# A change to a kernel

A Trainium2 kernel in raw Bass. Each change is traced through the code before it is run; then its result is given, and at the end why.

## The inputs

From the reference program:

~~~python
kernel_name = 'mk_adj_resnorm_d2_adj_256_8a5bd3'
~~~

The reference program's inputs, by name, type and shape:

~~~text
x: float32 [8, 2048, 256]
adj: int32 [2048, 2048]
L0_gnn_Wq: float32 [256, 256]
L0_gnn_bq: float32 [256]
L0_gnn_Wk: float32 [256, 256]
L0_gnn_bk: float32 [256]
L0_gnn_Wv: float32 [256, 256]
L0_gnn_bv: float32 [256]
L0_gnn_Wo: float32 [256, 256]
L0_gnn_bo: float32 [256]
L0_gnn_gamma: float32 [256]
L0_gnn_beta: float32 [256]
L1_gnn_W: float32 [256, 256]
L1_gnn_a: float32 [512, 1]
~~~

## The kernel

This version passes the check below. Parts that the changes do not touch are left out, as marked.

~~~python
from contextlib import ExitStack
import concourse.bass as bass
from concourse import mybir
ALU = mybir.AluOpType
ACT = mybir.ActivationFunctionType
F32 = mybir.dt.float32
BF16 = mybir.dt.bfloat16
I32 = mybir.dt.int32
I8 = mybir.dt.int8
P = 128
HEADS = 4
CLIP = 10.0
EPS = 1e-5
ALPHA = 0.2
BIG = 1.0e38
CW = 512
RING = 4
SEG = 256
def layer0(nc, x, xT, adjT, wqT, wkT, wvT, woT, bq, bk, bv, bo, gamma, beta, x1):
    B, N, F = x.shape
    KB = F // P
    DH = F // HEADS
    PAIRS = HEADS // 2
    JB = N // P
    NC = N // CW
    T = CW // P
    STEPS = NC * JB
    HALF = P // 2
    QUAD = P // HEADS
# ... lines 30 to 49 left out
    def count(b, per, n=0):
        i, s = b
        return i * per + (s * per + n)
    def batch_of(d, b):
        return d[b[0] + b[1]] if b[1] else d[b[0]]
    def following(b):
        return b[0], b[1] + 1
    def back(b, n, per):
        return (b, n) if n >= 0 else ((b[0], b[1] - 1), n + per)
    def use_number(b, n, more):
        skipped = 0 if more else sum(other < n for other in NEXT)
        return count(b, PRJ, FIRST + order.index(n) - skipped)
    def use_at(b, n, more):
        if n in uses:
            return b, uses[n]
        return (following(b), NEXT[n]) if more and n in NEXT else None
# ... lines 66 to 75 left out
    with ExitStack() as ctx:
        def sb(name, shape, dt=F32):
            return ctx.enter_context(nc.sbuf_tensor(name, shape, dt))
        def sem(name):
            return ctx.enter_context(nc.semaphore(name))
        clip_hi = sb("clip_hi", [P, JB, N], I8)
        x_cols = sb("x_cols", [P, KB, N])
        k_cols = sb("k_cols", [P, PAIRS, N])
        v_rows = sb("v_rows", [P, JB, F])
        q_cols = sb("q_cols", [P, 2, PAIRS, CW])
        probs = sb("probs", [P, RING, HEADS, CW])
        psums = sb("psums", [P, 2, HEADS, CW])
        inv_den = sb("inv_den", [P, 2, CW])
        seg_ctx = sb("seg_ctx", [P, 2, HALVES, CW])
        ctx_t = sb("ctx_t", [P, 2, HALVES, CW])
        x_rows = sb("x_rows", [P, 2, T, F])
        res = sb("res", [P, 2, T, F])
        wq = sb("wq", [P, KB, F])
        wk = sb("wk", [P, KB, F])
        wv = sb("wv", [P, KB, F])
        wo = sb("wo", [P, KB, F])
# ... lines 97 to 114 left out
        sc_ps = ctx.enter_context(nc.psum_tensor("sc_ps", [P, PAIRS, 2, CW], F32))
        ctx_ps = ctx.enter_context(nc.psum_tensor("ctx_ps", [P, HALVES, CW], F32))
        den_ps = ctx.enter_context(nc.psum_tensor("den_ps", [P, CW], F32))
        prj_ps = ctx.enter_context(nc.psum_tensor("prj_ps", [P, CW], F32))
        s_w = sem("weights_loaded")
# ... lines 120 to 157 left out
        adj_v = adjT.rearrange("(q a p) (c i) -> c q p a i", p=P, a=4, i=CW)
        block = ctx.enter_context(nc.Block())
        @block.sync
        def _(sp):
            for w, d in ((wk, wkT), (wv, wvT), (wq, wqT), (wo, woT)):
                sp.dma_start(w[:, :, :], d.rearrange("(k p) o -> p k o", p=P)).then_inc(s_w, 16)
            sp.dma_start(x_cols[:, :, :], xT[0].rearrange("(k p) n -> p k n", p=P)).then_inc(s_xT, 16)
            for i in range(NC * 4):
                if i >= 4:
                    sp.wait_ge(s_flag, 2 * (i - 3))
                sp.dma_start(stage[:, i % 4, :].rearrange("p (a i) -> p a i", a=4),
                             adj_v[i // 4, i % 4]).then_inc(s_adj[i % 4], 16)
            def load_rows(b, c):
                sp.wait_ge(s_xfree, count(b, NC, c + 1))
                sp.dma_start(x_rows[:, c % 2, :, :], batch_of(x, b)[c * CW:(c + 1) * CW, :]
                             .rearrange("(t p) f -> p t f", p=P)).then_inc(s_x[c % 2], 16)
            def store_x1(b, c):
                sp.wait_ge(s_n[1], count(b, NC * T, (c + 1) * T))
                sp.dma_start(batch_of(x1, b)[c * CW:(c + 1) * CW, :].rearrange("(t p) f -> p t f", p=P),
                             res[:, c % 2, :, :]).then_inc(s_x1[c % 2], 16)
            def chunk(b, c, prev, more):
# ... lines 179 to 181 left out
                if c == 2 and more:
                    sp.wait_ge(s_prj, use_number(b, LAST_Q, more) + 1)
                    sp.dma_start(x_cols[:, :, :], batch_of(xT, following(b))
                                 .rearrange("(k p) n -> p k n", p=P)).then_inc(s_xT, 16)
            def tail(b):
                store_x1(b, NC - 2)
                store_x1(b, NC - 1)
                for s in s_x1:
                    sp.wait_ge(s, 16 + 16 * B * NC // 2)
            run(sp, lambda: None, chunk, tail)
        @block.gpsimd
        def _(pool):
# ... lines 194 to 202 left out
            def inverse_deviation(b, c, which):
                pool.wait_ge(s_ag[which], count(b, NC * T, T * (c + 1)))
                pool.tensor_tensor(var_eps[:, which, :], mv[:, which, :, 1], eps_t[:, :], ALU.add)\
# ... lines 206 to 209 left out
                pool.tensor_tensor(less_mean[:, which, :], zeros[:, :], mv[:, which, :, 0], ALU.subtract)\
                    .then_inc(s_pw[which], 1)
                pool.wait_ge(s_pw[which], count(b, 2 * NC, 2 * (c + 1)))
                pool.tensor_tensor(nmr[:, which, :], less_mean[:, which, :], rstd[:, which, :], ALU.mult)\
                    .then_inc(s_rs[which], 1)
            def sum_segment(b, q):
                pool.wait_ge(s_den, count(b, SEGS, q + 1))
                for p in range(PAIRS):
                    pair = slice(2 * p, 2 * p + 2)
                    pool.wait_ge(s_exp, count(b, PAIRS * STEPS, PAIRS * (SJ * q + 1) + p + 1))
                    pool.tensor_tensor(psums[:, q % 2, pair, :], probs[:, (SJ * q) % RING, pair, :],
                                       probs[:, (SJ * q + 1) % RING, pair, :], ALU.add).then_inc(s_pool, 1)
            def add_segment(b, q):
# ... lines 223 to 228 left out
                pool.tensor_tensor(ctx_t[:, c % 2, :, :], ctx_t[:, c % 2, :, :], seg_ctx[:, q % 2, :, :],
                                   ALU.add).then_inc(s_acc, 1)
            def chunk(b, c, prev, more):
# ... lines 232 to 248 left out
        def _(act):
            for t, d in ((bo_r, bo), (gamma_r, gamma), (beta_r, beta)):
                act.dma_start(t[:, :], d.partition_broadcast(P)).then_inc(s_w, 16)
            with nc.allow_non_contiguous_dma(reason="256 biases, once"):
                act.dma_start(bq_c[:, :], bq.rearrange("(k p) -> p k", p=P)).then_inc(s_w, 16)
                act.dma_start(bk_c[:, :], bk.rearrange("(k p) -> p k", p=P)).then_inc(s_w, 16)
                act.dma_start(bv_c[:, :], bv.rearrange("(z p) -> p z", p=P)).then_inc(s_w, 16)
            act.preload_act_table_set("natural_log_exp_and_others")
            act.wait_ge(s_w, 160)
            def take_k(b, c, p):
                act.activation(k_cols[:, p, c * CW:(c + 1) * CW], prj_ps[:, :], ACT.Identity,
                               bias=bk_c[:, p:p + 1]).then_inc(s_k, 1)
                act.wait_ge(s_k, count(b, PAIRS * NC, PAIRS * c + p + 1))
                act.sem_inc(s_prjfree, 1)
            def take_q(b, c, p):
                act.activation(q_cols[:, c % 2, p, :], prj_ps[:, :], ACT.Identity,
                               bias=bq_c[:, p:p + 1]).then_inc(s_q, 1)
# ... lines 266 to 272 left out
            def take(of, use, number):
                kind, *which = use
                if kind in "kqv":
                    act.wait_ge(s_prj, number + 1)
                if kind == "v":
                    take_v(of, *which)
                if kind == "k":
                    take_k(of, *which)
                if kind == "q":
                    take_q(of, *which)
            def norm(b, c, t, which):
# ... lines 284 to 287 left out
                act.activation(res[:, c % 2, t, :], res[:, c % 2, t, :], ACT.Identity,
                               scale=rstd[:, which, t:t + 1], bias=nmr[:, which, t:t + 1])\
# ... lines 290 to 297 left out
            def prologue():
                for u, n in enumerate(NEXT):
                    take((0, 0), NEXT[n], u)
            def chunk(b, c, prev, more):
                for j in range(JB):
# ... lines 303 to 313 left out
                    used = use_at(b, n, more)
                    if used:
                        take(*used, use_number(b, n, more))
# ... lines 317 to 328 left out
        def _(pe):
# ... lines 330 to 332 left out
            pe.wait_ge(s_w, 160)
            pe.wait_ge(s_ones, 1)
            def project(b, use, number):
                kind, *which = use
                pe.wait_ge(s_prjfree, number + 1)
                if kind == "k":
                    c, p = which
                    for k in range(KB):
                        for g in range(P // QUAD):
                            at = p * P + g * QUAD
                            last = pe.matmul(prj_ps[quad(g), :], wk[:, k, at:at + QUAD],
                                             x_cols[:, k, c * CW:(c + 1) * CW], start=(k == 0), stop=(k == KB - 1))
                if kind == "q":
                    c, p = which
                    for k in range(KB):
                        for g in range(P // QUAD):
                            at = p * P + g * QUAD
                            last = pe.matmul(prj_ps[quad(g), :], wq[:, k, at:at + QUAD],
                                             x_cols[:, k, c * CW:(c + 1) * CW], start=(k == 0), stop=(k == KB - 1))
                if kind == "v":
                    two, = which
                    for t in range(2):
                        for k in range(KB):
                            for g in range(P // QUAD):
                                at = (2 * two + t) * P + g * QUAD
                                last = pe.matmul(prj_ps[quad(g), t * F:(t + 1) * F], x_cols[:, k, at:at + QUAD],
                                                 wv[:, k, :], start=(k == 0), stop=(k == KB - 1))
                if kind == "o":
# ... lines 361 to 363 left out
                    for z in range(HALVES):
                        for g in range(P // QUAD):
                            i = t * P + g * QUAD
                            last = pe.matmul(prj_ps[quad(g), 0:F], ctx_t[:, c % 2, z, i:i + QUAD], wo[:, z, :],
                                             start=(z == 0), stop=(z == HALVES - 1))
                last.then_inc(s_prj, 1)
            def scores(b, n):
# ... lines 371 to 375 left out
                for p in range(PAIRS):
                    pe.wait_ge(s_read, count(b, PAIRS * STEPS, PAIRS * n + p + 1))
                    for hh in range(2):
                        rows = head_rows(hh)
                        last = pe.matmul(sc_ps[:, p, hh, :], k_cols[rows, p, j * P:(j + 1) * P],
                                         q_cols[rows, c % 2, p, :], start=True, stop=True)
                    last.then_inc(s_fill, 1)
            def context(b, n):
# ... lines 384 to 390 left out
                for z in range(HALVES):
                    for h in range(HEADS):
                        at = h * DH + z * QUAD
                        last = pe.matmul(ctx_ps[quad(h), z, :], v_rows[:, j, at:at + QUAD],
                                         probs[:, n % RING, h, :], start=(n % SJ == 0), stop=(n % SJ == SJ - 1))
                last.then_inc(s_pv, 1)
            def denominator(b, q):
                pe.wait_ge(s_pool, count(b, PAIRS * SEGS, RING + PAIRS * (q + 1)))
                pe.wait_ge(s_ln, count(b, SEGS, q + 1))
                for h in range(HEADS):
                    last = pe.matmul(den_ps[quad(h), :], ones[:, :], psums[:, q % 2, h, :], start=True, stop=True)
                last.then_inc(s_den, 1)
            def prologue():
                pe.wait_ge(s_bo, HALVES)
                for z in range(HALVES):
                    last = pe.matmul(den_ps[:, 0:F], bv_w[:, z, :], wo[:, z, :],
                                     start=(z == 0), stop=(z == HALVES - 1))
                last.then_inc(s_bo, 1)
                pe.wait_ge(s_xT, 16)
                for u, n in enumerate(NEXT):
                    project(None, NEXT[n], u)
                pe.wait_ge(s_bo, HALVES + 2)
            def chunk(b, c, prev, more):
                for j in range(JB):
                    n = c * JB + j
                    scores(b, n)
                    used = use_at(b, n, more)
                    if used:
# ... lines 419 to 421 left out
                        if use[0] != "o":
                            project(of, use, use_number(b, n, more))
                        elif prev:
                            project(back(b, c - 1, NC), use, use_number(b, n, more))
                        elif use[1] == 0:
                            pe.wait_ge(s_prjfree, use_number(b, n, more) + 1)
# ... lines 428 to 442 left out
        def _(dve):
# ... lines 444 to 449 left out
            def bias_with_bv():
                dve.wait_ge(s_ones, 1)
                for z in range(HALVES):
                    dve.tensor_scalar(bv_w[:, z, :].rearrange("p (g m) -> p g m", g=P // QUAD),
                                      ones[:, None, :].broadcast_to([P, P // QUAD, QUAD]),
                                      bv_c[:, z:z + 1], float(CSEGS), ALU.mult, ALU.mult).then_inc(s_bo, 1)
                dve.wait_ge(s_bo, HALVES + 1)
                dve.tensor_tensor(bo_r[:, :], den_ps[:, 0:F], bo_r[:, :], ALU.add).then_inc(s_bo, 1)
            def normalise(b, q):
# ... lines 459 to 466 left out
                dve.tensor_tensor(to, ctx_ps[:, :, :], inv_den[:, q % 2, :][:, None, :].broadcast_to([P, HALVES, CW]),
                                  ALU.mult).then_inc(s_norm, 1)
            def add_bo(b, c, half):
# ... lines 470 to 473 left out
                dve.tensor_tensor(res[:, c % 2, two, :], x_rows[:, c % 2, two, :],
                                  bo_r[:, None, :].broadcast_to([P, 2, F]), ALU.add).then_inc(s_xb, 1)
            def add_beta(b, c, half):
                two = slice(2 * half, 2 * half + 2)
                dve.wait_ge(s_xb, count(b, 2 * NC, 2 * c + 2))
                dve.tensor_tensor(x_rows[:, c % 2, two, :], x_rows[:, c % 2, two, :],
                                  beta_r[:, None, :].broadcast_to([P, 2, F]), ALU.add).then_inc(s_xbeta, 1)
            def add_projection(b, c, t, number):
                dve.wait_ge(s_prj, number + 1)
                dve.wait_ge(s_xb, count(b, 2 * NC, 2 * c + 2))
                dve.tensor_tensor(res[:, c % 2, t, :], prj_ps[:, 0:F], res[:, c % 2, t, :], ALU.add)\
# ... lines 485 to 496 left out
            def times_gamma(b, c, half):
                two = slice(2 * half, 2 * half + 2)
                dve.wait_ge(s_n[0], count(b, NC * T, T * c + 2 * (half + 1)))
                dve.tensor_tensor(res[:, c % 2, two, :], res[:, c % 2, two, :],
                                  gamma_r[:, None, :].broadcast_to([P, 2, F]), ALU.mult).then_inc(s_gam, 1)
            def add_x(b, c, half):
# ... lines 503 to 505 left out
                dve.tensor_tensor(res[:, c % 2, two, :], res[:, c % 2, two, :],
                                  x_rows[:, c % 2, two, :], ALU.add).then_inc(s_z, 1)
# ... lines 508 to 510 left out
            def clip_piece(i):
# ... lines 512 to 514 left out
                dve.tensor_scalar(piece, piece, 0, int(2 * LIM), ALU.not_equal, ALU.mult).then_inc(s_flag, 1)
                dve.wait_ge(s_flag, 2 * i + 1)
                dve.tensor_scalar(clip_hi[:, 4 * q:4 * q + 4, c * CW:(c + 1) * CW],
                                  piece.rearrange("p (a i) -> p a i", a=4), -LIM, None, ALU.add)\
                   .then_inc(s_flag, 1)
            def prologue():
                dve.wait_ge(s_w, 160)
# ... lines 522 to 525 left out
            def clip(b, n, p):
# ... lines 527 to 533 left out
                dve.scalar_tensor_tensor(
                    out=probs[:, n % RING, pair, :], in0=sc_ps[:, p, :, :], scalar=-LIM,
                    in1=clip_hi[:, j, c * CW:(c + 1) * CW][:, None, :].broadcast_to([P, 2, CW]),
                    op0=ALU.max, op1=ALU.min).then_inc(s_read, 1)
            def chunk(b, c, prev, more):
                before = back(b, c - 1, NC)
                for j in range(JB):
# ... lines 541 to 561 left out
                    used = use_at(b, n, more)
                    if used:
                        of, (kind, *which) = used
                        if kind == "o" and prev:
                            add_projection(*before, *which, use_number(b, n, more))
                        if kind == "o" and not prev and which[0] == T - 1:
                            dve.wait_ge(s_prj, use_number(b, n, more) + 1)
                            dve.sem_inc(s_prjfree, T)
            def tail(b):
                c = NC - 1
                for t in range(T):
                    stats(b, c - 1, t)
                add_bo(b, c, 0)
                add_bo(b, c, 1)
                variance(b, c - 1, 1)
                add_beta(b, c, 0)
                add_beta(b, c, 1)
                for q in range(SEGS - 2, SEGS):
                    normalise(b, q)
                for t in range(T):
                    add_projection(b, c, t, LAST + t)
                variance(b, c, 0)
                for half in range(2):
                    times_gamma(b, c, half)
                for half in range(2):
                    add_x(b, c, half)
                for t in range(T):
# ... lines 589 to 595 stand in the diff
    NC = N // CW
    T = CW // P
    STEPS = NC * JB
    ERING = 8
# ... lines 600 to 609 stand in the diff
        return [u for u, at in enumerate(uses_at) if at == n]
    assert NC * T == JB and B % 2 == 0 and B >= 4
# ... lines 612 to 618 stand in the diff
    def of_batch(d, b):
        i, s = b
        return d.rearrange("(i s) n f -> i s n f", s=2)[i + s // 2, s % 2]
    def following(b):
        return b[0], b[1] + 1
    def chunk_before(b, c):
        return (b, c - 1) if c else ((b[0], b[1] - 1), NC - 1)
    def run(engine, steps, prologue, tail):
        prologue()
        steps((0, 0), [0], False, True)
        with engine.Fori(0, B // 2 - 1) as i:
            for s in range(2):
                steps((i, s), range(1, NC), True, True)
                steps((i, s + 1), [0], True, True)
        i = B // 2 - 1
        steps((i, 0), range(1, NC), True, True)
        steps((i, 1), [0], True, False)
        steps((i, 1), range(1, NC), True, False)
        tail((i, 1))
    with ExitStack() as ctx:
        def sb(name, shape, dt=F32):
            return ctx.enter_context(nc.sbuf_tensor(name, shape, dt))
        def sem(name):
            return ctx.enter_context(nc.semaphore(name))
# ... lines 643 to 658 stand in the diff
        ident = sb("ident", [P, P])
        rden = sb("rden", [P, 2, T])
        h = sb("h", [P, 2, T, F])
        neg = sb("neg", [P, T, F])
        trash = neg
        bn = sb("bn1", [P, T, 6])
        mv = sb("mv1", [P, T, 2])
        var_eps = sb("var_eps1", [P, T])
        tick = sb("tick1", [P, 1])
        pool_tick = sb("pool_tick", [P, 1])
        minus_half = sb("minus_half1", [P, T])
        rstd = sb("rstd1", [P, T])
        nmr = sb("nmr1", [P, T])
        halves = e[:, :, :].rearrange("p (s a) i -> p s (a i)", s=2).bitcast(I32)
        stages = [halves[:, 0, :], halves[:, 1, :],
                  h[:, :, :, :].rearrange("p s t f -> p (s t f)").bitcast(I32),
                  x_res[:, :, :, :].rearrange("p s t f -> p (s t f)").bitcast(I32)]
        prep_ps = ctx.enter_context(nc.psum_tensor("prep_ps", [P, 2, CW], F32))
        out_ps = ctx.enter_context(nc.psum_tensor("out_ps", [P, OUT_BANKS, CW], F32))
        s_w = sem("b_weights_loaded")
        s_adj = [sem(f"b_adj_loaded{i}") for i in range(4)]
        s_flag = sem("b_adj_flagged")
        s_mask = sem("mask_made")
        s_diag = sem("diagonal_set")
        s_id = sem("identity_made")
        s_wa = sem("wa_made")
        s_x = sem("x1_loaded")
        s_xr = [sem("x1_chunk_loaded0"), sem("x1_chunk_loaded1")]
        s_prep = sem("prep_filled")
        s_prepread = sem("prep_read")
        s_fifths = sem("s_fifth_made")
# ... lines 690 to 695 stand in the diff
        s_e = sem("weights_masked")
        s_mm = sem("products_added")
        s_rd = sem("denominators_inverted")
        s_h = sem("h_scaled")
        s_min = sem("h_below_zero")
        s_en = sem("h_exp")
        s_elu = sem("elu_made")
        s_r = sem("residual_added")
        s_bn = sem("b_stats")
        s_ag = sem("b_mean_var")
        s_ve = sem("b_var_eps")
        s_pw = sem("b_rstd")
        s_rs = sem("b_nmr")
        s_y = sem("out_normed")
        s_st = [sem("out_stored0"), sem("out_stored1")]
        adj_v = adjT.rearrange("(q a p) (c i) -> c q p a i", p=P, a=4, i=CW)
# ... lines 712 to 718 stand in the diff
            def load_x(b):
                sp.dma_start(x_in[:, :, :], of_batch(x1, b).rearrange("(j p) f -> p j f", p=P)).then_inc(s_x, 16)
            def load_chunk(b, c):
                sp.dma_start(x_res[:, c % 2, :, :], of_batch(x1, b)[c * CW:(c + 1) * CW, :]
                             .rearrange("(t p) f -> p t f", p=P)).then_inc(s_xr[c % 2], 16)
            def store_chunk(b, c):
# ... lines 725 to 730 stand in the diff
                    if i >= 4:
                        sp.wait_ge(s_mask, i - 3)
                    sp.dma_start(stages[i % 4].rearrange("p (a i) -> p a i", a=4),
                                 adj_v[i % NC, i // NC]).then_inc(s_adj[i % 4], 16)
                sp.wait_ge(s_mask, NC * 4)
                load_chunk((0, 0), 0)
# ... lines 737 to 747 stand in the diff
                    store_chunk(*before)
                    if more or c + 1 < NC:
                        sp.wait_ge(s_r, count(before[0], NC, before[1] + 1))
                        load_chunk(*((b, c + 1) if c + 1 < NC else (following(b), 0)))
            def tail(b):
                store_chunk(b, NC - 1)
                for s in s_st:
                    sp.wait_ge(s, 16 + 16 * B * NC // 2)
            run(sp, steps, prologue, tail)
# ... lines 757 to 763 stand in the diff
                               base=0, pattern=[[-1, P]], channel_multiplier=1).then_inc(s_id, 1)
            def reduce(b):
                p = b[1] % 2
                pool.wait_ge(s_best, count(b, JB, JB))
                pool.tensor_tensor(pool_tick[:, :], minus_half[:, 0:1], minus_half[:, 1:2], ALU.add)
                pool.partition_all_reduce(low[:, p, :], best[:, p, :], P, bass.bass_isa.ReduceOp.max)\
                    .then_inc(s_all, 1)
            def inverse_deviation(b, c):
                pool.wait_ge(s_ve, count(b, NC, c + 1))
                pool.tensor_tensor(rstd[:, :], var_eps[:, :], minus_half[:, :], ALU.pow).then_inc(s_pw, 1)
            def prologue():
                for j in range(JB):
                    if j % 4 == 0:
                        pool.wait_ge(s_mask, NC * (j // 4 + 1))
                    diag = mask[:, j, j * P:(j + 1) * P]
                    pool.affine_select(out=diag, in_=diag, compare_op=ALU.not_equal, fill=BIG,
                                       base=0, pattern=[[-1, P]], channel_multiplier=1).then_inc(s_diag, 1)
                reduce((0, 0))
            def steps(b, chunks, prev, more):
                for c in chunks:
                    if c == NC - 1 and more:
                        reduce(following(b))
                    if prev:
                        inverse_deviation(*chunk_before(b, c))
            def tail(b):
                inverse_deviation(b, NC - 1)
            run(pool, steps, prologue, tail)
        def bank(c, t):
            return (4 * (c % 2) + t) if t < 2 else t
        BANK_ORDER = (2, 3, 0, 1)
        @block.scalar
        def _(act):
            act.sem_inc(s_prepread, 2)
            act.preload_act_table_set("exp_and_others")
            act.wait_ge(s_w, 48)
            def take(b, u):
                p = b[1] % 2
                act.wait_ge(s_prep, count(b, USES, u + 1))
# ... lines 802 to 827 stand in the diff
                    act.wait_ge(s_rd, count(b, NC * T, T * c + k + 1))
                    act.activation(h[:, c % 2, t, :], out_ps[:, bank(c, t), 0:F], ACT.Identity,
                                   scale=rden[:, c % 2, t:t + 1]).then_inc(s_h, 1)
            def exp_h(b, c):
                act.wait_ge(s_h, count(b, NC * T, 2 * T + T * (c + 1)))
                act.activation(neg[:, :, :], h[:, c % 2, :, :], ACT.Relu, scale=-1.0).then_inc(s_min, 1)
                act.wait_ge(s_min, count(b, NC, c + 1))
                act.activation(neg[:, :, :], neg[:, :, :], ACT.Exp, scale=-1.0).then_inc(s_en, 1)
            def norm_h(b, c, t):
                if t == 0:
                    act.wait_ge(s_rs, count(b, NC, c + 1))
                act.activation(h[:, c % 2, t, :], h[:, c % 2, t, :], ACT.Identity,
                               scale=rstd[:, t:t + 1], bias=nmr[:, t:t + 1]).then_inc(s_y, 1)
            def prologue():
                for u in range(USES):
                    take((0, 0), u)
                for n in range(AHEAD):
                    sides((0, 0), n)
            def steps(b, chunks, prev, more):
                for c in chunks:
                    before = chunk_before(b, c)
                    for j in range(JB):
                        n = c * JB + j
                        if n + AHEAD < STEPS:
                            sides(b, n + AHEAD)
                        elif more:
                            sides(following(b), n + AHEAD - STEPS)
                        for u in uses_in(n - TAKEN) if more else ():
                            take(following(b), u)
                        if prev and j == 2:
                            scale_h(*before)
                        if prev and j == 4:
                            exp_h(*before)
                        if prev and 13 <= j < 13 + T // 2:
                            norm_h(*before, 2 * (j - 13))
                            norm_h(*before, 2 * (j - 13) + 1)
            def tail(b):
                scale_h(b, NC - 1)
                exp_h(b, NC - 1)
                for t in range(T):
                    norm_h(b, NC - 1, t)
            run(act, steps, prologue, tail)
        @block.tensor
# ... lines 871 to 877 stand in the diff
                pe.wait_ge(s_prepread, count(b, USES, u + 1))
                if u < TU:
                    k, g = divmod(u, NC)
# ... lines 881 to 899 stand in the diff
                    prepare((0, 0), u)
            order = [(j, (0, 1)) for j in range(LATE)] + [(j, (2, 3)) for j in range(LATE)] \
                + [(j, range(T)) for j in range(LATE, JB)]
            def steps(b, chunks, prev, more):
                p = b[1] % 2
                for c in chunks:
                    for j, ts in order:
                        n = c * JB + j
                        if n == 0 and 0 in ts:
                            pe.wait_ge(s_prepread, count(b, USES, 2 + USES))
                        if j == 0 and 0 in ts:
                            pe.wait_ge(s_h, count(b, NC * T, 2 * T + T * (c - 2) + T))
                        if j == 0 and 2 in ts:
                            pe.wait_ge(s_h, count(b, NC * T, 2 * T + T * (c - 1) + 2))
                        if 0 in ts:
# ... lines 915 to 921 stand in the diff
                            for u in uses_in(n) if more else ():
                                prepare(following(b), u)
            run(pe, steps, prologue, lambda b: None)
        @block.vector
        def _(dve):
            dve.sem_inc(s_h, 2 * T)
            dve.sem_inc(s_max, LRING)
            for s in s_st:
# ... lines 930 to 944 stand in the diff
                piece = stages[i % 4]
                dve.tensor_scalar(piece.bitcast(F32), piece, 0, 2 * BIG, ALU.is_gt, ALU.mult).then_inc(s_flag, 1)
                dve.wait_ge(s_flag, i + 1)
                dve.tensor_scalar(mask[:, 4 * q:4 * q + 4, c * CW:(c + 1) * CW],
                                  piece.bitcast(F32).rearrange("p (a i) -> p a i", a=4),
                                  -BIG, None, ALU.add).then_inc(s_mask, 1)
# ... lines 951 to 983 stand in the diff
                for t in BANK_ORDER:
                    dve.reciprocal(rden[:, c % 2, t:t + 1], out_ps[:, bank(c, t), F:F + 1]).then_inc(s_rd, 1)
            def elu(b, c):
                dve.wait_ge(s_en, count(b, NC, c + 1))
                dve.scalar_tensor_tensor(out=h[:, c % 2, :, :], in0=h[:, c % 2, :, :], scalar=0.0,
                                         in1=neg[:, :, :], op0=ALU.max, op1=ALU.add).then_inc(s_elu, 1)
            def residual(b, c):
                dve.wait_ge(s_elu, count(b, NC, c + 1))
                dve.wait_ge(s_xr[c % 2], count(b, 16 * (NC // 2), 16 * (c // 2 + 1)))
                dve.scalar_tensor_tensor(out=h[:, c % 2, :, :], in0=h[:, c % 2, :, :], scalar=-1.0,
                                         in1=x_res[:, c % 2, :, :], op0=ALU.add, op1=ALU.add).then_inc(s_r, 1)
            def stats(b, c, t):
                dve.wait_ge(s_r, count(b, NC, c + 1))
                dve.bn_stats(bn[:, t, :], h[:, c % 2, t, :]).then_inc(s_bn, 1)
            def variance(b, c):
                dve.wait_ge(s_bn, count(b, NC * T, T * (c + 1)))
                dve.memset(tick[:, :], 0.0)
                for t in range(T):
                    dve.bn_aggr(mv[:, t, :], bn[:, t, :]).then_inc(s_ag, 1)
                dve.wait_ge(s_ag, count(b, NC * T, T * (c + 1)))
                dve.tensor_scalar(var_eps[:, :], mv[:, :, 1], EPS, None, ALU.add).then_inc(s_ve, 1)
            def offset(b, c):
                dve.wait_ge(s_pw, count(b, NC, c + 1))
                dve.scalar_tensor_tensor(out=nmr[:, :], in0=mv[:, :, 0], scalar=-1.0, in1=rstd[:, :],
                                         op0=ALU.mult, op1=ALU.mult).then_inc(s_rs, 1)
            def prologue():
# ... lines 1010 to 1019 left out
                for k in range(4):
                    row_operation((0, 0), k)
                larger_side((0, 0), 0)
            def larger_side(b, n):
                tile = e[:, n % ERING, :]
                dve.wait_ge(s_lo, count(b, STEPS, n + 1))
                dve.wait_ge(s_hi, count(b, STEPS, n + 1))
                dve.tensor_tensor(tile, tile, e_low[:, n % LRING, :], ALU.max).then_inc(s_max, 1)
            def steps(b, chunks, prev, more):
                for c in chunks:
                    before = chunk_before(b, c)
                    for j in range(JB):
                        n = c * JB + j
                        tile = e[:, n % ERING, :]
                        if n + 1 < STEPS:
                            larger_side(b, n + 1)
                        elif more:
                            larger_side(following(b), 0)
                        dve.wait_ge(s_max, count(b, STEPS, LRING + n + 1))
                        dve.scalar_tensor_tensor(out=tile, in0=mask[:, j, c * CW:(c + 1) * CW], scalar=0.0,
                                                 in1=tile, op0=ALU.max, op1=ALU.min).then_inc(s_e, 1)
                        if prev and j == 2:
                            invert(*before)
                        if prev and j == 6:
                            elu(*before)
                        if prev and j == 8:
                            residual(*before)
                        if prev and j == 10:
                            for t in range(T):
                                stats(*before, t)
                        if prev and j == 11:
                            variance(*before)
                        if prev and j == 13:
                            offset(*before)
                        if more:
                            for m in range(JB):
                                if n == max_at(m):
                                    maximum(following(b), m)
                            if n == max_at(JB - 1) + 1:
                                fifths(following(b))
                            if n in ROWS_AT:
                                row_operation(following(b), ROWS_AT.index(n))
            def tail(b):
                c = NC - 1
                invert(b, c)
                elu(b, c)
                residual(b, c)
                for t in range(T):
                    stats(b, c, t)
                variance(b, c)
                offset(b, c)
            run(dve, steps, prologue, tail)
# ... lines 1072 to 1078 stand in the diff
    import concourse.bacc as bacc
    from concourse.bass_utils import run_bass_kernel_spmd
    x = np.asarray(x)
    arrays = {
        "x": x, "xT": x.transpose(0, 2, 1), "adjT": np.asarray(adj).T,
        "wqT": np.asarray(L0_gnn_Wq).T, "wkT": np.asarray(L0_gnn_Wk).T,
        "wvT": np.asarray(L0_gnn_Wv).T, "woT": np.asarray(L0_gnn_Wo).T.reshape(HEADS, 2, -1, x.shape[2]).transpose(1, 0, 2, 3).reshape(x.shape[2], -1),
        "bq": np.asarray(L0_gnn_bq), "bk": np.asarray(L0_gnn_bk), "bv": np.asarray(L0_gnn_bv).reshape(HEADS, 2, -1).transpose(1, 0, 2).reshape(-1),
        "bo": np.asarray(L0_gnn_bo), "gamma": np.asarray(L0_gnn_gamma), "beta": np.asarray(L0_gnn_beta),
        "W": np.asarray(L1_gnn_W), "a": np.asarray(L1_gnn_a),
    }
    arrays = {name: np.ascontiguousarray(v) for name, v in arrays.items()}
    nc = bacc.Bacc("TRN2", target_bir_lowering=False, num_devices=1, dynamic_dma_scratch_size=4096)
    args = [nc.dram_tensor(f"in_{name}", v.shape, mybir.dt.from_np(v.dtype), kind="ExternalInput").ap()
            for name, v in arrays.items()]
    out = nc.dram_tensor("out_0", x.shape, F32, kind="ExternalOutput").ap()
    build(nc, *args, out)
    r = run_bass_kernel_spmd(nc, [{f"in_{name}": v for name, v in arrays.items()}], core_ids=[0])
    return r.results[0]["out_0"]
~~~

## The check

Each version is built for the chip and then run in the instruction-level simulator with its race detector on. The run must end, and the outputs must be finite and agree with the reference within bounds. A version can fail by a data race, a semaphore race, a deadlock, NaN or inf, wrong values, a read of memory that it has not written, or a refusal by the build. The simulator fills memory that was never written with NaN and refuses most reads of bytes that still belong to an earlier tile.

## Change 1, to the kernel above

~~~diff
--- before.py
+++ after.py
@@ -589,7 +589,7 @@
                     stats(b, c, t)
                 variance(b, c, 1)
             run(dve, prologue, chunk, tail)
-def layer1(nc, x1, adjT, W, a, out):
+def layer1(nc, x1, adjT, W, a, s_d, rows_d, out):
     B, N, F = x1.shape
     KB = F // P
     JB = N // P
@@ -600,10 +600,10 @@
     AHEAD = 3
     LRING = 4
     OUT_BANKS = 6
-    TU, WU, SU = KB * NC, JB, NC
-    USES = TU + WU + SU
-    uses_at = [1 + u for u in range(TU)] + [10 + 27 * j // JB for j in range(JB)] \
-        + [37 + 2 * c for c in range(NC)]
+    TU, WU = KB * NC, JB
+    USES = TU + WU
+    RJ = N // P
+    uses_at = [1 + u for u in range(TU)] + [10 + 27 * j // JB for j in range(JB)]
     TAKEN = 4
     assert len(uses_at) == USES and uses_at[-1] + TAKEN < STEPS - AHEAD
     def uses_in(n):
@@ -612,7 +612,7 @@
     LATE = 3
     def max_at(j):
         return 17 + 27 * j // JB
-    ROWS_AT = (53, 55, 57, 59)
+    ROWS_AT = (54, 54, 55, 55)
     def count(b, per, n=0):
         i, s = b
         return i * (2 * per) + (s * per + n)
@@ -643,16 +643,16 @@
         mask = sb("mask", [P, JB, N], BF16)
         x_in = sb("x_in", [P, JB, F])
         x_cols = sb("x1_cols", [P, KB, N])
-        wh = sb("wh", [P, 2, JB, F + 2])
+        wh = sb("wh", [P, 2, JB, F + 3])
         s_fifth = sb("s_fifth", [P, 2, JB])
-        s_row = sb("s_row", [P, N])
+        s_c = sb("s_c", [P, RJ])
+        m_c = sb("m_c", [P, RJ])
+        rows_c = sb("rows_c", [P, 2, RJ])
         best = sb("best", [P, 2, N])
         low = sb("low", [P, 2, N])
         e = sb("e", [P, ERING, CW])
         e_low = sb("e_low", [P, LRING, CW])
-        w_ext = sb("w_ext", [P, KB, F + 1])
-        wa1 = sb("wa1", [P, KB])
-        wa1_b = sb("wa1_b", [P, KB, P])
+        w_ext = sb("w_ext", [P, KB, F + 2])
         a1_r = low[:, 0, 0:F]
         a2_r = low[:, 0, F:2 * F]
         x_res = sb("x_res", [P, 2, T, F])
@@ -690,6 +690,11 @@
         s_best = sem("best_updated")
         s_all = sem("best_reduced")
         s_rows = sem("rows_made")
+        s_sout = sem("own_terms_stored")
+        s_sin = sem("own_terms_spread")
+        s_m = sem("maxima_spread")
+        s_rout = sem("rows_stored")
+        s_rin = sem("rows_loaded")
         s_hi = sem("high_side_ready")
         s_lo = sem("low_side_ready")
         s_max = sem("larger_side_taken")
@@ -712,7 +717,7 @@
         block = ctx.enter_context(nc.Block())
         @block.sync
         def _(sp):
-            sp.dma_start(w_ext[:, :, 1:F + 1], W.rearrange("(k p) o -> p k o", p=P)).then_inc(s_w, 16)
+            sp.dma_start(w_ext[:, :, 2:F + 2], W.rearrange("(k p) o -> p k o", p=P)).then_inc(s_w, 16)
             for r, i in ((a1_r, 0), (a2_r, 1)):
                 sp.dma_start(r[:, :], a.rearrange("(s o) one -> s (o one)", s=2)[i].partition_broadcast(P))\
                   .then_inc(s_w, 16)
@@ -725,6 +730,21 @@
                 sp.wait_ge(s_y, count(b, NC * T, T * (c + 1)))
                 sp.dma_start(of_batch(out, b)[c * CW:(c + 1) * CW, :].rearrange("(t p) f -> p t f", p=P),
                              h[:, c % 2, :, :]).then_inc(s_st[c % 2], 16)
+            def spread_own(b):
+                sp.wait_ge(s_prepread, count(b, USES, 2 + TU + WU))
+                with nc.allow_non_contiguous_dma(reason="2048 values a batch"):
+                    sp.dma_start(s_d[0].rearrange("(j p) -> p j", p=P), wh[:, b[1] % 2, :, 0]).then_inc(s_sout, 16)
+                sp.wait_ge(s_sout, count(b, 16, 16))
+                sp.dma_start(s_c[:, :], s_d[0].rearrange("(p j) -> p j", p=P)).then_inc(s_sin, 16)
+            def make_rows(b):
+                p = b[1] % 2
+                sp.wait_ge(s_all, count(b, 1, 1))
+                sp.dma_start(m_c[:, :], low[0:1, p, :].rearrange("o (q j) -> o q j", j=RJ)).then_inc(s_m, 16)
+                sp.wait_ge(s_rows, count(b, 4, 4))
+                sp.dma_start(rows_d.rearrange("r (p j) -> p r j", p=P), rows_c[:, :, :]).then_inc(s_rout, 16)
+                sp.wait_ge(s_rout, count(b, 16, 16))
+                sp.dma_start(best[:, p, :], rows_d[0].partition_broadcast(P)).then_inc(s_rin, 16)
+                sp.dma_start(low[:, p, :], rows_d[1].partition_broadcast(P)).then_inc(s_rin, 16)
             def prologue():
                 load_x((0, 0))
                 for i in range(NC * 4):
@@ -737,11 +757,17 @@
                 load_chunk((0, 0), 1)
                 sp.wait_ge(s_prep, TU)
                 load_x((0, 1))
+                spread_own((0, 0))
+                make_rows((0, 0))
             def steps(b, chunks, prev, more):
                 for c in chunks:
                     if c == 1 and more and not (isinstance(b[0], int) and 2 * b[0] + b[1] + 2 >= B):
                         sp.wait_ge(s_prep, count(following(b), USES, TU))
                         load_x((b[0], b[1] + 2))
+                    if c == 2 and more:
+                        spread_own(following(b))
+                    if c == NC - 1 and more:
+                        make_rows(following(b))
                     if not prev:
                         continue
                     before = chunk_before(b, c)
@@ -757,7 +783,7 @@
         @block.gpsimd
         def _(pool):
             pool.memset(ident[:, :], 0.0).then_inc(s_id, 1)
-            pool.memset(wh[:, :, :, F + 1:F + 2], 1.0).then_inc(s_id, 1)
+            pool.memset(wh[:, :, :, F + 2:F + 3], 1.0).then_inc(s_id, 1)
             pool.memset(minus_half[:, :], -0.5).then_inc(s_id, 1)
             pool.wait_ge(s_id, 3)
             pool.affine_select(out=ident[:, :], in_=ident[:, :], compare_op=ALU.not_equal, fill=1.0,
@@ -802,26 +828,22 @@
                 if u < TU:
                     dst = x_cols[:, u // NC, (u % NC) * CW:(u % NC + 1) * CW]
                     src = prep_ps[:, u % 2, :]
-                elif u < TU + WU:
-                    dst = wh[:, p, u - TU, 0:F + 1]
-                    src = prep_ps[:, u % 2, 0:F + 1]
                 else:
-                    c = u - TU - WU
-                    dst = s_row[:, c * CW:(c + 1) * CW]
-                    src = prep_ps[:, u % 2, :]
+                    dst = wh[:, p, u - TU, 0:F + 2]
+                    src = prep_ps[:, u % 2, 0:F + 2]
                 act.activation(dst, src, ACT.Copy).then_inc(s_prepread, 1)
             def sides(b, n):
                 c, j = divmod(n, JB)
                 p = b[1] % 2
                 if n == 0:
-                    act.wait_ge(s_rows, count(b, 4, 4))
+                    act.wait_ge(s_rin, count(b, 32, 32))
                     act.wait_ge(s_fifths, count(b, 1, 1))
                 act.wait_ge(s_max, count(b, STEPS, n + 1))
                 act.activation(e_low[:, n % LRING, :], low[:, p, c * CW:(c + 1) * CW], ACT.Exp,
                                bias=s_fifth[:, p, j:j + 1]).then_inc(s_lo, 1)
                 act.wait_ge(s_mm, count(b, STEPS, n + 1))
                 act.activation(e[:, n % ERING, :], best[:, p, c * CW:(c + 1) * CW], ACT.Exp,
-                               bias=wh[:, p, j, 0:1]).then_inc(s_hi, 1)
+                               bias=wh[:, p, j, 1:2]).then_inc(s_hi, 1)
             def scale_h(b, c):
                 act.wait_ge(s_st[c % 2], count(b, 16 * (NC // 2), 16 * (c // 2 + 1)))
                 for k, t in enumerate(BANK_ORDER):
@@ -871,7 +893,7 @@
         def _(pe):
             pe.sem_inc(s_mm, ERING)
             pe.wait_ge(s_id, 4)
-            pe.wait_ge(s_wa, 2 * KB + KB)
+            pe.wait_ge(s_wa, 2 * KB)
             def prepare(b, u):
                 if u == 0:
                     pe.wait_ge(s_x, count(b, 16, 16))
@@ -881,19 +903,13 @@
                     for t in range(T):
                         last = pe.transpose(prep_ps[:, u % 2, t * P:(t + 1) * P],
                                             x_in[:, g * T + t, k * P:(k + 1) * P], ident[:, :])
-                elif u < TU + WU:
+                else:
                     if u == TU:
                         pe.wait_ge(s_prepread, count(b, USES, 2 + TU))
                     j = u - TU
                     for k in range(KB):
-                        last = pe.matmul(prep_ps[:, u % 2, 0:F + 1], x_cols[:, k, j * P:(j + 1) * P],
+                        last = pe.matmul(prep_ps[:, u % 2, 0:F + 2], x_cols[:, k, j * P:(j + 1) * P],
                                          w_ext[:, k, :], start=(k == 0), stop=(k == KB - 1))
-                else:
-                    c = u - TU - WU
-                    for k in range(KB):
-                        last = pe.matmul(prep_ps[:, u % 2, :], wa1_b[:, k, :],
-                                         x_cols[:, k, c * CW:(c + 1) * CW],
-                                         start=(k == 0), stop=(k == KB - 1))
                 last.then_inc(s_prep, 1)
             def prologue():
                 for u in range(USES):
@@ -915,7 +931,7 @@
                             pe.wait_ge(s_e, count(b, STEPS, n + 1))
                         for t in ts:
                             last = pe.matmul(out_ps[:, bank(c, t), 0:F + 1],
-                                             e[:, n % ERING, t * P:(t + 1) * P], wh[:, p, j, 1:F + 2],
+                                             e[:, n % ERING, t * P:(t + 1) * P], wh[:, p, j, 2:F + 3],
                                              start=(j == 0), stop=(j == JB - 1))
                         if T - 1 in ts:
                             last.then_inc(s_mm, 1)
@@ -930,15 +946,10 @@
                 dve.sem_inc(s, 16)
             dve.wait_ge(s_w, 48)
             for k in range(KB):
-                for i, (row, dst) in enumerate(((a1_r, wa1[:, k:k + 1]), (a2_r, w_ext[:, k, 0:1]))):
-                    dve.tensor_tensor_reduce(out=trash[:, 2 * k + i, :], in0=w_ext[:, k, 1:F + 1], in1=row[:, :],
+                for i, (row, dst) in enumerate(((a1_r, w_ext[:, k, 0:1]), (a2_r, w_ext[:, k, 1:2]))):
+                    dve.tensor_tensor_reduce(out=trash[:, 2 * k + i, :], in0=w_ext[:, k, 2:F + 2], in1=row[:, :],
                                              scale=1.0, scalar=0.0, op0=ALU.mult, op1=ALU.add,
                                              accum_out=dst).then_inc(s_wa, 1)
-            dve.wait_ge(s_wa, 2 * KB)
-            dve.wait_ge(s_id, 1)
-            for k in range(KB):
-                dve.tensor_scalar(wa1_b[:, k, :], a1_r[:, 0:P], 0.0, wa1[:, k:k + 1], ALU.mult, ALU.add)\
-                   .then_inc(s_wa, 1)
             def mask_piece(i):
                 q, c = divmod(i, NC)
                 dve.wait_ge(s_adj[i % 4], 16 * (i // 4 + 1))
@@ -951,33 +962,32 @@
             def fifths(b):
                 p = b[1] % 2
                 dve.wait_ge(s_prepread, count(b, USES, 2 + TU + WU))
-                dve.tensor_scalar(s_fifth[:, p, :], wh[:, p, :, 0], ALPHA, None, ALU.mult)\
+                dve.tensor_scalar(s_fifth[:, p, :], wh[:, p, :, 1], ALPHA, None, ALU.mult)\
                    .then_inc(s_fifths, 1)
             def maximum(b, j):
                 p = b[1] % 2
                 dve.wait_ge(s_prepread, count(b, USES, 2 + TU + j + 1))
                 if j == 0:
-                    dve.tensor_scalar(best[:, p, :], mask[:, 0, :], wh[:, p, 0, 0:1], None, ALU.min)\
+                    dve.tensor_scalar(best[:, p, :], mask[:, 0, :], wh[:, p, 0, 1:2], None, ALU.min)\
                        .then_inc(s_best, 1)
                 else:
                     dve.wait_ge(s_best, count(b, JB, j))
-                    dve.scalar_tensor_tensor(out=best[:, p, :], in0=mask[:, j, :], scalar=wh[:, p, j, 0:1],
+                    dve.scalar_tensor_tensor(out=best[:, p, :], in0=mask[:, j, :], scalar=wh[:, p, j, 1:2],
                                              in1=best[:, p, :], op0=ALU.min, op1=ALU.max).then_inc(s_best, 1)
             def row_operation(b, k):
-                p = b[1] % 2
                 if k == 0:
-                    dve.wait_ge(s_prepread, count(b, USES, 2 + USES))
-                    dve.wait_ge(s_all, count(b, 1, 1))
-                    dve.tensor_tensor(low[:, p, :], low[:, p, :], s_row[:, :], ALU.add).then_inc(s_rows, 1)
+                    dve.wait_ge(s_sin, count(b, 16, 16))
+                    dve.wait_ge(s_m, count(b, 16, 16))
+                    dve.tensor_tensor(m_c[:, :], m_c[:, :], s_c[:, :], ALU.add).then_inc(s_rows, 1)
                 if k == 1:
                     dve.wait_ge(s_rows, count(b, 4, 1))
-                    dve.scalar_tensor_tensor(out=low[:, p, :], in0=low[:, p, :], scalar=ALPHA, in1=low[:, p, :],
+                    dve.scalar_tensor_tensor(out=m_c[:, :], in0=m_c[:, :], scalar=ALPHA, in1=m_c[:, :],
                                              op0=ALU.mult, op1=ALU.max).then_inc(s_rows, 1)
                 if k == 2:
                     dve.wait_ge(s_rows, count(b, 4, 2))
-                    dve.tensor_tensor(best[:, p, :], s_row[:, :], low[:, p, :], ALU.subtract).then_inc(s_rows, 1)
+                    dve.tensor_tensor(rows_c[:, 0, :], s_c[:, :], m_c[:, :], ALU.subtract).then_inc(s_rows, 1)
                 if k == 3:
-                    dve.scalar_tensor_tensor(out=low[:, p, :], in0=s_row[:, :], scalar=ALPHA, in1=low[:, p, :],
+                    dve.scalar_tensor_tensor(out=rows_c[:, 1, :], in0=s_c[:, :], scalar=ALPHA, in1=m_c[:, :],
                                              op0=ALU.mult, op1=ALU.subtract).then_inc(s_rows, 1)
             def invert(b, c):
                 dve.wait_ge(s_mm, count(b, STEPS, ERING + (c + 1) * JB))
@@ -1072,7 +1082,9 @@
 def build(nc, x, xT, adjT, wqT, wkT, wvT, woT, bq, bk, bv, bo, gamma, beta, W, a, out):
     x1 = nc.dram_tensor("x1", tuple(x.shape), F32, kind="Internal").ap()
     layer0(nc, x, xT, adjT, wqT, wkT, wvT, woT, bq, bk, bv, bo, gamma, beta, x1)
-    layer1(nc, x1, adjT, W, a, out)
+    s_d = nc.dram_tensor("s_own", (1, x.shape[1]), F32, kind="Internal").ap()
+    rows_d = nc.dram_tensor("rows", (2, x.shape[1]), F32, kind="Internal").ap()
+    layer1(nc, x1, adjT, W, a, s_d, rows_d, out)
 def kernel(x, adj, L0_gnn_Wq, L0_gnn_bq, L0_gnn_Wk, L0_gnn_bk, L0_gnn_Wv, L0_gnn_bv, L0_gnn_Wo, L0_gnn_bo,
            L0_gnn_gamma, L0_gnn_beta, L1_gnn_W, L1_gnn_a):
     import numpy as np
~~~

### Trace

1. Hunks in order.
- `layer1` takes two DRAM tensors, `s_d` and `rows_d`.
- `TU, WU`, `USES`: the NC row uses leave; `RJ = N // P`.
- `ROWS_AT = (54, 54, 55, 55)` replaces `(53, 55, 57, 59)`.
- `wh` gets F + 3 columns; `s_c`, `m_c`, `rows_c` are new; `s_row`, `wa1`, `wa1_b` leave; `w_ext` gets F + 2 columns.
- Five new semaphores: `s_sout`, `s_sin`, `s_m`, `s_rout`, `s_rin`.
- Sync: W goes to columns 2 and up; `spread_own` and `make_rows` added, with calls in the prologue and at c == 2 and c == NC - 1.
- Pool: the ones column moves to F + 2.
- Scalar: `take` shortened; `sides` waits on `s_rin`; its bias becomes column 1.
- Tensor: waits for `s_wa` 2 * KB; F + 2 columns in prep, `2:F + 3` in the product.
- Vector: `wa` sums go into `w_ext` columns 0 and 1; `fifths` and `maximum` read column 1; the row operations work on `[P, RJ]`.
- `build` makes the two DRAM tensors.

2. Sizes. N is 2048 by the note "2048 values a batch", F is 256, CW 512. So NC = 4, JB = 16, STEPS = 64, RJ = 16, KB = 2, TU = 8, WU = 16, USES = 24. `uses_at` has 8 + 16 = 24 entries, so the length assertion holds. Its last is 10 + 27 * 15 // 16 = 35, and 35 + 4 = 39 < 61 holds.

3. Do the column indices agree? `w_ext` column 0 is W·a1, column 1 W·a2, 2 to F + 1 W. The prep matmul writes 258 fp32 columns, 1032 bytes in one 2 KiB bank. `take` copies them to `wh[..., 0:F + 2]`. Column F + 2 = 258 is the ones column, set by Pool before `s_id` reaches 4, which PE awaits. The product reads `2:F + 3`, 257 columns, and `invert` reads column F of `out_ps`, the ones sum. All agree.

4. Does the removed Vector block take a needed wait with it? It held `s_wa` 2 * KB and `s_id` 1 before `wa1_b`. PE now waits for `s_wa` >= 2 * KB = 4, which is the four reductions' increments. `wa1_b` has no printed reader left. The weights are covered by Vector's `s_w` 48 before those reductions. Closed.

5. `spread_own` for (0,0): it waits for `s_prepread` 2 + 8 + 16 = 26, two from the initial increment plus 24 copies. Column 0 of `wh` is therefore complete. The store posts `s_sout` 16, is awaited, then `s_c` is loaded. The Trainium skill's DMA page says a dependent DMA needs the full completion count of the first, and that wait is there. The scatter order `(j p)` and load order `(p j)` both name element j * 128 + p by its flat index, so `s_c[p, j]` is own term 16p + j. `m_c[p, j]` takes low element 16p + j from partition 0, the same index.

6. Is the `m_c` source shape legal? The source is `[1, 128, 16]` in one partition, the destination `[128, 16]`; both hold 2048 elements with a contiguous run of 16. Dim 0 of the source is the partition and later dims stay inside it, as the SBUF page requires. Whether the builder insists on equal rank is not shown; it stays a small open risk.

7. Reuse across batches. Is `s_d` overwritten while the last load still reads it? Sync passes `s_rows` 4 in `make_rows`, and Vector's row operation 0 waited for `s_sin` before that, so the load has landed. `rows_c` is rewritten after `s_m` of the next batch, issued after `s_rout`. `low[:, p, :]` is reloaded after `s_rows` 4, behind `s_m`, so the `m_c` read is finished. `best` is reloaded after `s_all`, when the reduction has read it. These close, provided each batch really makes four `s_rows` increments.

8. Does each batch make four? In the prologue, the printed `for k in range(4): row_operation((0, 0), k)` runs k = 0, 1, 2, 3 and `s_rows` goes 1, 2, 3, 4. The waits are 1 for k = 1 and 2 for k = 2; batch (0,0) is served.

9. In `steps` the unchanged lines are `if n in ROWS_AT:` and `row_operation(following(b), ROWS_AT.index(n))`. Each n = c * JB + j occurs once per batch. With the old tuple, `index` gave 0, 1, 2, 3. With `(54, 54, 55, 55)`, n = 54 gives `index(54)` = 0, the first match only, and n = 55 gives `index(55)` = 2. Operations 1 and 3 are never emitted for any later batch.

10. Following that for batch (0,1), from b = (0,0), c = 3. At n = 54, j = 6, operation 0 waits for `s_sin` count((0,1), 16, 16) = 32 and `s_m` 32. Both come from Sync: `spread_own` at c == 2, `make_rows` at c == 3 after `s_all`. Vector's maxima end at n = 17 + 27 * 15 // 16 = 42, so Pool can reduce and these are met. `s_rows` becomes 5.

11. At n = 55, operation 2 waits for `s_rows` count((0,1), 4, 2) = 0 * 8 + 4 + 2 = 6. Only Vector's row operations increment `s_rows` in the printed code. Its value is 5 and the increment to 6 would be from operation 1, which does not exist. Vector stops there. Sync's `make_rows((0,1))` waits for 8, Scalar's `sides` for `s_rin` 64, PE for `s_e`. Nothing can release any of them.

12. Could another failure come sooner? The maximum work (n = 17 to 42) and `fifths` at 43 do not touch the new buffers. The prologue's DMAs are ordered as in steps 5 and 7. SBUF shrinks: `s_row` alone was 8 KiB per partition, the additions are a few hundred bytes. A refusal of the rank in step 6 is possible only; the missing operation is certain on every schedule. Forecast: a hang at the second batch's third row operation.

Verdict before the run: it deadlocks (chance of passing: 3 in 100).

### Result

The version deadlocked.

~~~text
DeadlockException: Deadlock detected!
simulate(): machine quiescent with 25 timeline(s) still parked — deadlock:
  Core 0: DVE waits for an instruction of its own.
  The program has branches, so an instruction said to be still to come may never run.
  Core 0: DVE is stuck at I-13742 (TensorTensor, kernel.py:988): rows_made (Sem163) is 5 and must be >= 6. DVE I-13731 (TensorTensor, kernel.py:981) adds 1 on each pass of its loop, and DVE is stuck in that loop at I-13742; 5 
~~~

## Trying a fix

Steps 9 to 11 found this: the message, cut after "5", shows DVE's operation 2 (I-13742) with `rows_made` at 5, needing 6; I-13731 is operation 0. With `ROWS_AT` holding repeats, the repair must emit every position matching n, in order, keeping the new tuple.

~~~diff
--- before.py
+++ after.py
@@ -1068,6 +1068,7 @@
                             if n == max_at(JB - 1) + 1:
                                 fifths(following(b))
-                            if n in ROWS_AT:
-                                row_operation(following(b), ROWS_AT.index(n))
+                            for k, at in enumerate(ROWS_AT):
+                                if at == n:
+                                    row_operation(following(b), k)
             def tail(b):
                 c = NC - 1
~~~

Operations 0 and 1 now run at n = 54, 2 and 3 at n = 55, so each batch adds four to `s_rows` and the waits for 1, 2 and 4 are met. `s_sin` and `s_m` need only work done by n = 42. The risk is a race hidden so far in reuse of `rows_d`, `s_d` or `low` across batches; the chain through `s_rin`, Scalar, Vector and `s_rows` appears to order it. A pass is likely. Chance of passing: 90 in 100.

The patched version passed the check.

The run confirms the cause and that no second fault stands behind it in the simulator; the patched version was not run on a chip. The patch cures the fault and gives up nothing of the change. One forecast statement is false: "`s_sin` and `s_m` need only work done by n = 42". Sync reaches `make_rows` after storing chunk 1, whose `s_y` comes at n = 45 and 46, still before 54.

## Why change 1 failed

The rule comes from the code: `index` returns the first match, so a lookup by value serves one operation for each distinct entry. Before the change the same lookup lines were protected by the four distinct entries of `(53, 55, 57, 59)`.

A chip would be harmed too: the missing increment is absent from the program itself, and the Trainium skill's page on debugging hangs lists unsatisfiable semaphore waits as a cause of hangs. A chip was not run.

The trace in hindsight. The forecast was right, and steps 9 to 11 decided it. Recounted: `uses_at` ends at 35, the maxima at n = 42, `s_sin` and `s_m` are awaited at 32, Sync awaits `s_rows` 8, and the count in `sides` for batch (0,1) is `s_rin` 64. Two remarks are false, and neither changes the forecast. Step 5 says that both orders name element j * 128 + p; the load order `(p j)` names 16p + j, as the step's own conclusion has it. Step 11 has Scalar waiting for `s_rin` 64, but Scalar stops sooner: `sides` for n = 61 of batch (0,0) needs `s_max` 62, and Vector, stopped at n = 55, has left it at 4 + 57 = 61.

Step 6 left open whether the builder takes the `[1, 128, 16]` source for `m_c`; the version was built and simulated past that transfer, so it does. The patched version passed, which bears out step 7: once each batch makes its four `s_rows` increments, the check finds no race in the reuse of the buffers.

To carry over. When a schedule tuple is changed so that entries repeat, check every lookup of it: `index` finds only the first match, so count the operations emitted per batch against the semaphore increments that the waits expect.
